# A change to a kernel

A Trainium2 kernel in Tile. Each change is traced through the code before it is run; then its result is given, and at the end why.

## The inputs

The reference program's inputs, by name, type and shape:

~~~text
x: float32 [16, 256, 256]
ctx_1024: float32 [16, 256, 256]
mask_BxS2_bk1: bool [16, 256]
L0_attn_A: float32 [64, 64]
L0_attn_Bm: float32 [256, 64]
L0_attn_W_imp: float32 [256, 64]
L0_attn_W_router: float32 [64, 256]
L0_attn_compress: float32 [64, 256, 128]
L0_attn_K: float32 [8192, 128]
L0_attn_V: float32 [8192, 256]
L0_xattn_Wq: float32 [256, 1024]
L0_xattn_Wkv: float32 [256, 2048]
L0_xattn_Wo: float32 [1024, 256]
L0_xattn_bo: float32 [256]
L0_ffn_controller: float32 [256, 32, 4]
L0_ffn_f1: float32 [256, 32, 4, 32]
L0_ffn_bias: float32 [32, 4, 32]
L0_ffn_f2: float32 [32, 4, 32, 256]
~~~

## The kernel

This version passes the check below.

~~~python
from contextlib import ExitStack
from functools import partial
import concourse.bass as bass
import concourse.tile as tile
from concourse import mybir
from concourse._compat import with_exitstack
F32 = mybir.dt.float32
FR = mybir.dt.float32r
BF = mybir.dt.bfloat16
U32 = mybir.dt.uint32
U8 = mybir.dt.uint8
AF = mybir.ActivationFunctionType
ALU = mybir.AluOpType
AX = mybir.AxisListType
PSUM = bass.MemoryType.PSUM
DRAM = bass.MemoryType.DRAM
B, S, D, T = 16, 256, 256, 4096
NT = T // 128
R, NC, NK, SD = 128, 64, 8192, 64
H, DH = 16, 64
NQ = 0
E5 = 148.4131591025766
EM5 = 0.006737946999085467
@with_exitstack
def decoder(ctx, tc, x, xT, cT, mT, A, AT, Bm, WiT, WrT, comp, KT, V, Wq, Wkv, Wo, bo,
            ctl, f1, fb, f2, ident, tie, bd4, out):
    nc = tc.nc
    vec, act, pool, pe, sp = nc.vector, nc.scalar, nc.gpsimd, nc.tensor, nc.sync
    def mm3(ps, lh, ll, rh, rl, start, stop):
        pe.matmul(ps, lh, rh, start=start, stop=False)
        pe.matmul(ps, lh, rl, start=False, stop=False)
        return pe.matmul(ps, ll, rh, start=False, stop=stop)
    cst = ctx.enter_context(tc.tile_pool(name="cst", bufs=1))
    dr = ctx.enter_context(tc.tile_pool(name="dr", bufs=1, space=DRAM))
    idt = cst.tile([128, 128], F32, name="idt")
    sp.dma_start(idt, ident)
    mhalf = cst.tile([128, 1], F32, name="mhalf")
    pool.memset(mhalf, -0.5)
    scd = dr.tile([128, 4096], F32, name="scd")
    wks = dr.tile([128, 2, 2, 2048], F32, name="wks")
    x1d = [dr.tile([256, D], F32, name=f"x1d{b}") for b in range(B)]
    x1td = [dr.tile([128, 2, S], F32, name=f"x1td{b}") for b in range(B)]
    khd = [dr.tile([2, 64, H, S], F32, name=f"khd{p}") for p in range(B // 2)]
    vsd = [dr.tile([512, 1024], F32, name=f"vsd{p}") for p in range(B // 2)]
    x2d = [dr.tile([256, D], F32, name=f"x2d{b}") for b in range(B)]
    pmd = [dr.tile([128, 256], F32, name=f"pmd{b}") for b in range(B)]
    qd = [dr.tile([4, 128, 512], F32, name=f"qd{b}") for b in range(NQ)]
    zd = [dr.tile([8, 256], F32, name=f"zd{m}") for m in range(2 * B)]
    def ln_stats(y, sm):
        st = sm.tile([128, 6], F32, name="ln_st", tag="ln_st")
        vec.bn_stats(st, y)
        mv = sm.tile([128, 2], F32, name="ln_mv", tag="ln_mv")
        vec.bn_aggr(mv, st)
        rs = sm.tile([128, 1], F32, name="ln_rs", tag="ln_rs")
        pool.tensor_scalar(rs, mv[:, 1:2], 1e-5, None, ALU.add)
        pool.tensor_tensor(rs, rs, mhalf, ALU.pow)
        return mv, rs
    def ln_apply(dst, y, st):
        vec.tensor_scalar(dst, y, st[0][:, 0:1], st[1], ALU.subtract, ALU.mult)
    def layernorm(dst, y, sm):
        ln_apply(dst, y, ln_stats(y, sm))
    def split(hdst, ldst, f):
        act.copy(hdst, f)
        pool.tensor_tensor(ldst, f, hdst, ALU.subtract)
    sc = cst.tile([128, 2, 128], F32, name="sc")
    xb = cst.tile([128, 2, 256], F32, name="xb")
    def load_xb(b):
        sp.dma_start(xb, xT[:, b * 256:(b + 1) * 256].rearrange("(c p) s -> p c s", p=128))
    def load_sc(b, src):
        v = src.rearrange("(q c b) (k r) -> c b q k r", c=2, b=B, r=128)
        return [sp.dma_start(sc[:, dc, :], v[dc, b]) for dc in range(2)][1]
    def routing(KTh, KTl):
        with ExitStack() as es:
            ent = lambda **k: es.enter_context(tc.tile_pool(**k))
            p1 = ent(name="p1", bufs=1)
            cp = ent(name="cmp", bufs=5)
            kp = ent(name="kst", bufs=2)
            ps_c = ent(name="ps_c", bufs=2, space=PSUM)
            ps_r = ent(name="ps_r", bufs=2, space=PSUM)
            ps_a = ent(name="ps_a", bufs=1, space=PSUM)
            ps_s = ent(name="ps_s", bufs=2, space=PSUM)
            bank = lambda p, tag: p.tile([128, 512], F32, name=tag, tag=tag)
            Tk = p1.tile([128, 2, 2, 64], F32, name="sq")
            for a in range(2):
                sp.dma_start(Tk[0:64, 0, a], A)
                sp.dma_start(Tk[0:64, 1, a], AT)
            for a in range(2):
                sp.dma_start(Tk[64:128, 0, a], A)
            bm = p1.tile([128, 2, 64], F32, name="bm")
            sp.dma_start(bm, Bm.rearrange("(c p) n -> p c n", p=128))
            wr = p1.tile([128, 2, 64], F32, name="wr")
            sp.dma_start(wr, WrT.rearrange("(c p) n -> p c n", p=128))
            xf = p1.tile([128, 8, 2, 512], F32, name="xf")
            xl = xf.rearrange("p g c t -> p (g c t)")
            for g in range(8):
                sp.dma_start(xf[:, g], xT[:, g * 512:(g + 1) * 512].rearrange("(c p) t -> p c t", p=128))
            wit = p1.tile([64, 256], F32, name="wit")
            sp.dma_start(wit, WiT)
            hpm = p1.tile([128, 2, 16, 32], F32, name="hpm")
            pool.memset(hpm, 0.0)
            w2 = p1.tile([128, 32], F32, name="w2")
            pool.memset(w2, 0.0)
            def load_comp(c, cf=None):
                if cf is None:
                    cf = cp.tile([128, 2048], F32, name="cf")
                sp.dma_start(cf, comp[:, c * 2048:(c + 1) * 2048])
                cfs.append(cf)
            cfs = []
            for c in range(5):
                load_comp(c)
            sq = [Tk]
            for k in range(7):
                t0 = sq[-1]
                ps = bank(ps_c, "chain")
                pe.matmul(ps[:, 0:128], t0[0:64, 1], t0[0:64, 0].rearrange("p a e -> p (a e)"), start=True, stop=True)
                pe.matmul(ps[:, 128:256], t0[0:64, 0], t0[0:64, 1].rearrange("p a e -> p (a e)"), start=True, stop=True)
                t1 = p1.tile([128, 2, 2, 64], F32, name=f"sq{k}")
                vec.tensor_copy(t1, ps[:, 0:256].rearrange("p (x a e) -> p x a e", x=2, a=2))
                sq.append(t1)
            sk = []
            for k in range(4):
                p, pp = sq[2 * k], sq[2 * k + 1]
                t = p1.tile([128, 2, 64], F32, name=f"sk{k}")
                ps = bank(ps_a, "hps")
                pe.matmul(ps[0:64, 0:64], pp[0:64, 1, 0], p[0:64, 0, 0], start=True, stop=True)
                act.copy(t[0:64, 0], ps[0:64, 0:64])
                act.copy(t[64:128, 0], pp[64:128, 0, 0])
                act.copy(t[0:64, 1], p[0:64, 0, 0])
                act.copy(t[64:128, 1], idt[64:128, 64:128])
                sk.append(t)
            u = p1.tile([128, 2048], F32, name="u0")
            for g in range(8):
                ps = bank(ps_s, "scp")
                for dc in range(2):
                    for a in range(2):
                        pe.matmul(ps[a * 64:(a + 1) * 64, 0:256], bm[:, dc, :], xf[:, g, dc, a::2],
                                  start=(dc == 0), stop=(dc == 1))
                (vec.tensor_copy if g % 2 else act.copy)(u[:, g * 256:(g + 1) * 256], ps[:, 0:256])
            hT = p1.tile([64, 16], F32, name="hT")
            last = {}
            u0 = u
            for k in range(4):
                n = 2048 >> (2 * k + 2)
                ps = bank(ps_a, "vps")
                v = u.rearrange("p (n f) -> p n f", f=4) if k < 3 else u.rearrange("p (n f) -> p n f", f=2)
                nh = 2 if k == 0 else 1
                for hf in range(nh):
                    m = slice(hf * n // nh, (hf + 1) * n // nh)
                    for l in range(2):
                        for a in range(2 if k < 3 else 1):
                            mm = pe.matmul(ps[a * 64:(a + 1) * 64, m] if k < 3 else ps[0:64, 0:16], sk[k][:, l, :],
                                      v[:, m, 2 * a + l] if k < 3 else v[:, :, l], start=(l == 0), stop=(l == 1))
                    last[k] = mm
                    if k < 3:
                        if hf == 0:
                            u = p1.tile([128, n], F32, name=f"u{k + 1}")
                            u1 = u if k == 0 else u1
                        vec.tensor_copy(u[:, m], ps[:, m])
                    else:
                        vec.tensor_copy(hT, ps[0:64, 0:16])
            er = p1.tile([128, NT, 64], F32, name="er")
            mx = p1.tile([128, NT], F32, name="mx")
            def prefer(g, after):
                rt = bank(ps_r, "rt")
                with tc.issue_after(after.ins):
                    for dc in range(2):
                        for a in range(2):
                            pe.matmul(rt[a * 64:(a + 1) * 64, :], wr[:, dc, :], xf[:, g * 2 + a, dc, :],
                                      start=(dc == 0), stop=(dc == 1))
                rs = p1.tile([128, 512], F32, name="rs", bufs=2)
                act.copy(rs, rt)
                rp = bank(ps_c, "chain")
                with tc.issue_after(after.ins):
                    for k in range(4):
                        pe.transpose(rp[:, k * 128:(k + 1) * 128], rs[:, k * 128:(k + 1) * 128], idt)
                rv = rp.rearrange("p (k a n) -> p a k n", a=2, n=64)
                m_ = mx[:, g * 8:g * 8 + 8].rearrange("p (a k) -> p a k", a=2)
                e_ = er[:, g * 8:g * 8 + 8, :].rearrange("p (a k) n -> p a k n", a=2)
                vec.tensor_reduce(m_, rv, AX.X, ALU.max)
                vec.tensor_tensor(e_, rv, m_.unsqueeze(3).broadcast_to([128, 2, 4, 64]), ALU.subtract)
                ex = act.activation(e_, e_, AF.Exp)
                vec.tensor_reduce(m_, e_, AX.X, ALU.add)
                return ex
            prefer(0, last[1])
            prefer(1, last[3])
            hpp = bank(ps_a, "hps")[:, 0:32].rearrange("p (c b) -> p c b", b=16)
            for dc in range(2):
                pe.matmul(hpp[:, dc, :], wit[:, dc * 128:(dc + 1) * 128], hT, start=True, stop=True)
            vec.tensor_copy(hpm.rearrange("p c (j i) q -> p c j (i q)", j=4)[:, :, :, 0:100:33],
                            hpp.rearrange("p c (j i) -> p c j i", i=4))
            ips = bank(ps_a, "vps")
            for i in range(4):
                for dc in range(2):
                    for j in range(4):
                        b = j * 4 + i
                        mm = pe.matmul(ips[j * 32:(j + 1) * 32, 0:256], hpm[:, dc, b, :], xf[:, b // 2, dc, (b % 2) * 256:(b % 2) * 256 + 256],
                                  start=(i == 0 and dc == 0), stop=(i == 3 and dc == 1), tile_position=(0, j * 32))
            nm = p1.tile([128, 1], F32, name="nm")
            vec.tensor_reduce(nm, ips[:, 0:256], AX.X, ALU.max)
            vec.tensor_scalar(nm, nm, -1.0, None, ALU.mult)
            il = u1[:, 0:256]
            ss = p1.tile([128, 1], F32, name="ss")
            act.activation(il, ips[:, 0:256], AF.Exp, bias=nm, accum_out=ss)
            load_comp(5, u0)
            prefer(2, mm)
            ex = prefer(3, mm)
            load_xb(0)
            load_comp(6, xl[:, 4096:6144])
            load_comp(7, xl[:, 6144:8192])
            for c in range(8):
                kf = kp.tile([128, 1024], F32, name="kf", bufs=3)
                sl = slice(c * 1024, c * 1024 + 1024)
                sp.dma_start(kf, KT[:, sl])
                with tc.issue_after(ex.ins):
                    act.copy(KTh[:, sl], kf)
                pool.tensor_tensor(KTl[:, sl], kf, KTh[:, sl], ALU.subtract)
            vec.reciprocal(mx, mx)
            tps = bank(ps_a, "hps")
            for hf in range(2):
                pe.transpose(tps[:, hf * 128:(hf + 1) * 128], il[:, hf * 128:(hf + 1) * 128], idt)
            vec.tensor_tensor(hpm.rearrange("p h (j i) q -> p h j (i q)", j=4)[:, :, :, 0:100:33],
                              tps[:, 0:256].rearrange("p (h j i) -> p h j i", h=2, j=4)[:, :, :, 0:4],
                              mx.rearrange("p (j i h) -> p h j i", h=2, i=4), ALU.mult)
            nps = bank(ps_a, "vps")
            for i in range(4):
                for hf in range(2):
                    for j in range(4):
                        b = j * 4 + i
                        pe.matmul(nps[j * 32:(j + 1) * 32, 0:64], hpm[:, hf, b, :], er[:, b * 2 + hf, :],
                                  start=(i == 0 and hf == 0), stop=(i == 3 and hf == 1), tile_position=(0, j * 32))
            nw = p1.tile([128, 2, 64], F32, name="nw")
            rn = p1.tile([128, 1], F32, name="rn")
            vec.tensor_reduce(rn, nps[:, 0:64], AX.X, ALU.add)
            vec.scalar_tensor_tensor(rn, ss, 1e-8, rn, ALU.mult, ALU.add)
            vec.reciprocal(rn, rn)
            vec.tensor_scalar(nw, nps[:, 0:64].unsqueeze(1).broadcast_to([128, 2, 64]), rn, None, ALU.mult)
            wps = bank(ps_a, "hps")
            pe.transpose(wps[:, 0:128], nw.rearrange("p a n -> p (a n)"), idt)
            for g in range(2):
                r = slice(g * 64, g * 64 + 64)
                vec.tensor_copy(w2[r, g * 16:g * 16 + 16].rearrange("n (j i) -> n j i", i=4),
                                wps[r, 0:128].rearrange("n (j q) -> n j q", j=4)[:, :, 0:4])
            for c in range(8):
                so = xl[:, c * 512:(c + 1) * 512]
                ps = bank(ps_s, "scp")
                for q in range(4):
                    pe.matmul(ps[q * 32:(q + 1) * 32, :], w2, cfs[c][:, q * 512:(q + 1) * 512], start=True, stop=True,
                              tile_position=(0, q * 32))
                if c % 2:
                    act.copy(so, ps)
                else:
                    vec.tensor_copy(so, ps)
                if c in (3, 7):
                    if c == 7:
                        load_sc(0, xl[:, 0:4096])
                    sl = slice(c * 512 - 1536, c * 512 + 512)
                    sp.dma_start(scd[:, sl], xl[:, sl])
    def layer_a(wqh, wql):
        with ExitStack() as es:
            ent = lambda **k: es.enter_context(tc.tile_pool(**k))
            kp = ent(name="a_k", bufs=1, side="right")
            KTh = kp.tile([128, NK], FR, name="KTh")
            KTl = kp.tile([128, NK], FR, name="KTl")
            routing(KTh, KTl)
            ssp = [ent(name=f"a_s{k}", bufs=1) for k in range(2)]
            wp = ent(name="a_w", bufs=2)
            gp = ent(name="a_g", bufs=12)
            tp = ent(name="a_t", bufs=1)
            sm = ent(name="a_sm", bufs=6)
            psS = ent(name="psS", bufs=2, space=PSUM)
            psP = ent(name="psP", bufs=2, space=PSUM)
            psQ = ent(name="psQ", bufs=1, space=PSUM)
            psT = ent(name="psT", bufs=1, space=PSUM)
            def evac(ps):
                f = tp.tile([128, 512], F32, name="sf", bufs=4)
                act.copy(f, ps)
                return f
            cts = [None]
            vw_ = {}
            def wkv_unit(c):
                f = tp.tile([128, 512], F32, name="sf", bufs=4)
                t = tp.tile([128, 2, 512], FR, name="st", bufs=1)
                dc, o = c // 4, (c % 4) * 512
                with tc.issue_after(scl[1].ins):
                    sp.dma_start(f, Wkv[dc * 128:(dc + 1) * 128, o:o + 512])
                with tc.issue_after(ev[0].ins):
                    split(t[:, 0, :], t[:, 1, :], f)
                sp.dma_start(wks[:, :, dc, o:o + 512], t.bitcast(F32))
            def wq_unit(c):
                f = tp.tile([128, 512], F32, name="sf", bufs=4)
                dc, o = c // 2, (c % 2) * 512
                sp.dma_start(f, Wq[dc * 128:(dc + 1) * 128, o:o + 512])
                split(wqh[:, dc, o:o + 512], wql[:, dc, o:o + 512], f)
            def load_pair(p):
                cth = tp.tile([128, 2, 512], FR, name="cth")
                ctl_ = tp.tile([128, 2, 512], FR, name="ctl")
                for dc in range(2):
                    f = tp.tile([128, 512], F32, name="sf", bufs=4)
                    sp.dma_start(f, cT[dc * 128:(dc + 1) * 128, p * 512:(p + 1) * 512])
                    split(cth[:, dc, :], ctl_[:, dc, :], f)
                cts[0] = cth, ctl_
            def k_unit(p, c):
                cth, ctl_ = cts[0]
                w = wp.tile([128, 2, 2, 128], FR, name="kw")
                sp.dma_start(w.bitcast(F32), wks[:, :, :, c * 128:(c + 1) * 128])
                ps = psP.tile([128, 512], F32, name="pj")
                for dc in range(2):
                    mm3(ps, w[:, 0, dc, :], w[:, 1, dc, :], cth[:, dc, :], ctl_[:, dc, :], dc == 0, dc == 1)
                f = evac(ps).rearrange("q (b s) -> q b s", b=2)
                for hp in range(2):
                    sp.dma_start(khd[p][:, :, 2 * c + hp, :].rearrange("b d s -> d b s"), f[hp * 64:(hp + 1) * 64])
            def v_unit(p, c, tt):
                cth, ctl_ = cts[0]
                if tt == 0:
                    vw_[c] = wp.tile([128, 2, 2, 256], FR, name="vw")
                    sp.dma_start(vw_[c].bitcast(F32), wks[:, :, :, 1024 + c * 256:1280 + c * 256])
                w = vw_[c]
                ps = psP.tile([128, 512], F32, name="pj")
                for k in range(2):
                    tk = slice(tt * 256 + k * 128, tt * 256 + k * 128 + 128)
                    for dc in range(2):
                        mm3(ps[:, k * 256:(k + 1) * 256], cth[:, dc, tk], ctl_[:, dc, tk],
                            w[:, 0, dc, :], w[:, 1, dc, :], dc == 0, dc == 1)
                f = evac(ps)
                sp.dma_start(vsd[p][tt * 256:(tt + 1) * 256, c * 256:(c + 1) * 256].rearrange("(k q) n -> q k n", q=128),
                             f.rearrange("q (k n) -> q k n", k=2))
            def make_q(b):
                if b:
                    load_xb(b)
                    scl[b] = load_sc(b, scd)
                ps = psQ.tile([128, 512], F32, name="pq")
                for dc in range(2):
                    pe.matmul(ps[:, 0:256], sc[:, dc, :], xb[:, dc, :], start=(dc == 0), stop=(dc == 1))
                qh = tp.tile([128, 256], FR, name="qh", bufs=2)
                ql = tp.tile([128, 256], FR, name="ql", bufs=2)
                qf = tp.tile([128, 256], F32, name="qf")
                act.copy(qf, ps[:, 0:256])
                split(qh, ql, qf)
                qs[b] = qh, ql
            sqr = 1.0 / (float(R) ** 0.5)
            qs, s_, g_, y_, scl, ev, sl_, x1T = {}, {}, {}, {}, {}, {}, {}, {}
            def score_chunk(n, c):
                qh, ql = qs[n // 2]
                tk = slice((n % 2) * 128, (n % 2) * 128 + 128)
                if c == 0:
                    s_[n] = ssp[n % 2].tile([128, NK], F32, name="s")
                ps = psS.tile([128, 1024], F32, name="ss")
                for k in range(2):
                    o = slice(c * 1024 + k * 512, c * 1024 + k * 512 + 512)
                    sl_[n, c] = mm3(ps[:, k * 512:(k + 1) * 512], qh[:, tk], ql[:, tk], KTh[:, o], KTl[:, o], True, True)
                ev[n] = act.copy(s_[n][:, c * 1024:(c + 1) * 1024], ps)
            def topk_max(n):
                s = s_[n]
                m8 = sm.tile([128, 8], F32, name="m8")
                vec.max(m8, s)
                w = sm.tile([128, 8], F32, name="w")
                nm = sm.tile([128, 1], F32, name="nm")
                act.mul(nm, m8[:, 0:1], -sqr)
                sw = sm.tile([128, 1], F32, name="sw")
                act.activation(w, m8, AF.Exp, bias=nm, scale=sqr, accum_out=sw)
                g_[n] = m8, w, sw
            def topk_index(n):
                m8, w, sw = g_[n]
                i8 = sm.tile([128, 8], U32, name="i8")
                vec.max_index(i8, m8, s_.pop(n))
                vec.reciprocal(sw, sw)
                act.activation(w, w, AF.Copy, scale=sw)
                gs = []
                for k in range(8):
                    g = gp.tile([128, D], F32, name="g")
                    pool.indirect_dma_start(out=g, out_offset=None, in_=V,
                                            in_offset=bass.IndirectOffsetOnAxis(ap=i8[:, k:k + 1], axis=0))
                    gs.append(g)
                g_[n] = gs, w
            def load_x(n):
                y_[n] = tp.tile([128, D], F32, name="y", bufs=3)
                sp.dma_start(y_[n], x[n * 128:n * 128 + 128, :])
            def combine(n):
                gs, w = g_.pop(n)
                y = y_[n]
                if n == N - 1:
                    for k in range(8):
                        vec.scalar_tensor_tensor(y, gs[k], w[:, k:k + 1], y, ALU.mult, ALU.add)
                else:
                    for k in range(8):
                        act.activation(gs[k], gs[k], AF.Copy, scale=w[:, k:k + 1])
                        if k:
                            pool.tensor_tensor(gs[0], gs[0], gs[k], ALU.add)
                    pool.tensor_tensor(y, y, gs[0], ALU.add)
                sq = gs[1]
                st = sm.tile([128, 4], F32, name="lst")
                act.activation(sq, y, AF.Copy, scale=-1.0 / D, accum_out=st[:, 0:1])
                act.activation(sq, y, AF.Square, bias=st[:, 0:1], accum_out=st[:, 1:2])
                pool.tensor_scalar(st[:, 1:2], st[:, 1:2], 1.0 / D, 1e-5, ALU.mult, ALU.add)
                pool.tensor_tensor(st[:, 1:2], st[:, 1:2], mhalf, ALU.pow)
                act.activation(st[:, 2:3], st[:, 0:1], AF.Copy, scale=st[:, 1:2])
                y_[n] = y, st
            def finish(n):
                b, tt = n // 2, n % 2
                tk = slice(tt * 128, tt * 128 + 128)
                y, st = y_.pop(n)
                act.activation(y, y, AF.Identity, scale=st[:, 1:2], bias=st[:, 2:3])
                sp.dma_start(x1d[b][tk, :], y)
                ps = psT.tile([128, 512], F32, name="pt")
                for dc in range(2):
                    pe.transpose(ps[:, dc * 128:(dc + 1) * 128], y[:, dc * 128:(dc + 1) * 128], idt)
                f = tp.tile([128, 2, 128], F32, name="x1f", bufs=1)
                act.copy(f, ps[:, 0:256].rearrange("p (c t) -> p c t", c=2))
                sp.dma_start(x1td[b][:, :, tk], f)
            def q_unit(b, g):
                if g == 0:
                    f = tp.tile([128, 512], F32, name="sf", bufs=4)
                    sp.dma_start(f, x1td[b].rearrange("p c t -> p (c t)"))
                    x1T[b] = [tp.tile([128, 2, 256], FR, name=f"x1T{l}", bufs=1) for l in range(2)]
                    split(*x1T[b], f.rearrange("p (c t) -> p c t", c=2))
                xh, xl = x1T[b]
                ps = psP.tile([128, 512], F32, name="pj")
                for c in range(2):
                    w = slice((2 * g + c) * 128, (2 * g + c) * 128 + 128)
                    for dc in range(2):
                        mm3(ps[:, c * 256:(c + 1) * 256], wqh[:, dc, w], wql[:, dc, w], xh[:, dc, :], xl[:, dc, :], dc == 0, dc == 1)
                sp.dma_start(qd[b][g], evac(ps))
            make_q(0)
            for c in range(8):
                score_chunk(0, c)
            make_q(1)
            N = 2 * B
            nq = [0]
            qpos = lambda n: () if n < 5 or n >= N or nq[0] >= 4 * NQ else (4,) if n >= 40 else (4,)
            for n in range(N + 2):
                fill = []
                if n < N:
                    topk_max(n)
                    if n == 0:
                        for c in range(8):
                            wkv_unit(c)
                    if 1 <= n < 5:
                        wq_unit(n - 1)
                    if n % 4 == 0:
                        load_pair(n // 4)
                    p, r = n // 4, n % 4
                    units = [partial(k_unit, p, c) for c in range(8)]
                    for c in range(4):
                        units[4 * c + 2:4 * c + 2] = [partial(v_unit, p, c, 0), partial(v_unit, p, c, 1)]
                    o = (0, 3, 7, 11, 16)
                    fill = units[o[r]:o[r + 1]]
                for c in range(8):
                    if n + 1 < N:
                        score_chunk(n + 1, c)
                    if fill and c in (1,2,3,5,7):
                        g = sl_.get((n + 1 - 0, c))
                        with tc.issue_after(g.ins) if g else ExitStack():
                            fill.pop(0)()
                    if c in qpos(n):
                        with tc.issue_after(sl_[n + 1, c].ins) if n + 1 < N else ExitStack():
                            q_unit(*divmod(nq[0], 4))
                        nq[0] += 1
                    if c == 5:
                        if 0 <= n - 2 < N:
                            finish(n - 2)
                        if 0 <= n - 1 < N:
                            load_x(n - 1)
                        if n < N:
                            topk_index(n)
                while fill:
                    fill.pop(0)()
                if 0 <= n - 1 < N:
                    combine(n - 1)
                if n % 2 == 1 and (n + 1) // 2 + 1 < B:
                    make_q((n + 1) // 2 + 1)
    def layer_b(wqh, wql):
        with ExitStack() as es:
            ent = lambda **k: es.enter_context(tc.tile_pool(**k))
            lp = ent(name="b_l", bufs=3, side="right")
            ep = ent(name="b_e", bufs=4, side="right")
            e1 = ent(name="b_e1", bufs=2)
            cb = ent(name="b_c", bufs=1)
            ez = ent(name="b_ez", bufs=7)
            up = ent(name="b_u", bufs=3)
            cw = ent(name="b_cw", bufs=1)
            op = ent(name="b_o", bufs=2)
            sm = ent(name="b_sm", bufs=2)
            psE = ent(name="psE", bufs=4, space=PSUM)
            psA = ent(name="psA", bufs=2, space=PSUM)
            psQ = ent(name="psQ", bufs=1, space=PSUM)
            psO = ent(name="psO", bufs=1, space=PSUM)
            mu = cb.tile([128, 2, 16], U8, name="mu")
            sp.dma_start(mu, mT.rearrange("(c p) b -> p c b", p=128))
            ub = cb.tile([128, 2, 16], F32, name="ub")
            vec.tensor_copy(ub, mu)
            vec.tensor_scalar(ub, ub, E5 - EM5, EM5, ALU.mult, ALU.add)
            vts = []
            for k in range(2):
                vts.append(cb.tile([128, 2, 512], F32, name=f"v{k}"))
            on = cb.tile([128, 2, 32], F32, name="on")
            pool.memset(on, 0.0)
            for r in range(2):
                pool.memset(on[:, r, r * 16:r * 16 + 16], 1.0)
            qk, uz_, o_, x1_, z_, x1T, es_ = {}, {}, {}, {}, {}, {}, {}
            def load_batch(b):
                xh = e1.tile([128, 2, 256], FR, name="x1Th")
                xl = e1.tile([128, 2, 256], FR, name="x1Tl")
                xf = e1.tile([128, 2, 256], F32, name="x1Tf", bufs=1)
                sp.dma_start(xf, x1td[b])
                split(xh, xl, xf)
                x1T[b] = xh, xl
            def load_x1(b):
                x1 = op.tile([128, 2, D], F32, name="x1", bufs=3)
                sp.dma_start(x1, x1d[b].rearrange("(c p) d -> p c d", p=128))
                pool.tensor_tensor(x1, x1, bob.unsqueeze(1).broadcast_to([128, 2, D]), ALU.add)
                x1_[b] = x1
            def load_quarter(i):
                b, g = i // 4, i % 4
                p, k = b // 2, b % 2
                if g == 0 and b >= NQ:
                    load_batch(b)
                hs = slice(g * 4, g * 4 + 4)
                rows = slice(0, 64), slice(64, 128)
                k1 = lp.tile([128, 4, 256], FR, name="k1")
                k2 = lp.tile([128, 2, 256], FR, name="k2")
                kf = lp.tile([128, 4, 256], F32, name="kf", bufs=2)
                kg = lp.tile([128, 2, 256], F32, name="kg", bufs=2)
                kh = lp.tile([128, 2, 256], FR, name="kh", bufs=1)
                for hp in range(2):
                    sp.dma_start(kf[rows[hp]], khd[p][k, :, hs, :])
                for hp in range(2):
                    sp.dma_start(kg[rows[hp]], khd[p][k, :, g * 4 + hp:g * 4 + 4:2, :])
                act.copy(k1, kf)
                split(kh, k2, kg)
                q1 = lp.tile([128, 2, 2, 256], FR, name="q1")
                if b < NQ:
                    ps = lp.tile([128, 512], F32, name="qf", bufs=2)
                    sp.dma_start(ps, qd[b][g])
                else:
                    xh, xl = x1T[b]
                    ps = psQ.tile([128, 512], F32, name="pq")
                    for c in range(2):
                        w = slice((2 * g + c) * 128, (2 * g + c) * 128 + 128)
                        for dc in range(2):
                            mm3(ps[:, c * 256:(c + 1) * 256], wqh[:, dc, w], wql[:, dc, w], xh[:, dc, :], xl[:, dc, :], dc == 0, dc == 1)
                pv = ps.rearrange("p (c s) -> p c s", c=2)
                for hp in range(2):
                    act.copy(q1[rows[hp], hp], pv[rows[hp]])
                for hp in range(2):
                    vec.tensor_tensor(q1[rows[1 - hp], hp], pv[rows[hp]], q1[rows[hp], hp], ALU.subtract)
                qk[i] = q1, k1, k2
            def load_v(m):
                b, g = m // 2, m % 2
                p, o = b // 2, (b % 2) * 256
                sp.dma_start(vts[m % 2], vsd[p][o:o + 256, g * 512:(g + 1) * 512].rearrange("(c j) n -> j c n", j=128))
            def scores(m, pr):
                b = m // 2
                q1, k1, k2 = qk[2 * m + pr // 2]
                pq = pr % 2
                e = ep.tile([128, 1024], F32, name="e")
                pss = [psE.tile([128, 2, 256], F32, name=f"sps{a}", bufs=2) for a in range(2)]
                for jc in range(2):
                    j = slice(jc * 128, jc * 128 + 128)
                    for hp in range(2):
                        pe.matmul(pss[hp][:, jc, :], k1[:, pq * 2 + hp, j], q1[:, hp, pq, :], start=True, stop=False)
                    for hp in range(2):
                        hs = slice(hp * 64, hp * 64 + 64)
                        pe.matmul(pss[hp][:, jc, :], k2[hs, pq, j], q1[hs, hp, pq, :], start=False, stop=True)
                for hp in range(2):
                    act.activation(e.rearrange("p (c a s) -> p a c s", c=2, a=2)[:, hp], pss[hp], AF.Exp, scale=DH ** -0.5)
                for jc in range(2):
                    w = e[:, jc * 512:(jc + 1) * 512]
                    vec.tensor_scalar(w, w, ub[:, jc, b:b + 1], EM5, ALU.min, ALU.max)
                es = ez.tile([128, 512], F32, name="es")
                pool.tensor_tensor(es, e[:, 0:512], e[:, 512:1024], ALU.add)
                return e, es
            def weigh(m, pr, e, es):
                v = vts[m % 2]
                if pr == 0:
                    uz_[m] = up.tile([128, 4, 256], F32, name="uz")
                    es_[m] = []
                es_[m].append(es)
                av = psA.tile([128, 512], F32, name="av")
                for jc in range(2):
                    for hp in range(2):
                        h = pr * 2 + hp
                        pe.matmul(av[hp * 64:(hp + 1) * 64, 0:256], v[:, jc, h * 64:(h + 1) * 64],
                                  e[:, jc * 512 + hp * 256:jc * 512 + hp * 256 + 256], start=(jc == 0), stop=(jc == 1))
                if pr == 3:
                    for r in range(2):
                        for q in range(4):
                            pe.matmul(av[q * 32:(q + 1) * 32, 256:512], on[:, r, :],
                                      es_[m][q % 2 * 2 + r][:, (q // 2) * 256:(q // 2) * 256 + 256],
                                      start=(r == 0), stop=(r == 1), tile_position=(0, q * 32))
                act.copy(uz_[m][:, pr, :], av[:, 0:256])
                if pr == 3:
                    es_.pop(m)
                    zr = up.tile([128, 256], F32, name="zr", bufs=2)
                    vec.reciprocal(zr, av[:, 256:512])
                    sp.dma_start(zd[m], zr[0:128:16, :])
                    z_[m] = op.tile([128, 4, 256], F32, name="rz", bufs=2)
                    for hp in range(2):
                        sp.dma_start(z_[m][hp * 64:hp * 64 + 64].rearrange("p a s -> p (a s)"),
                                     zd[m][hp * 4:hp * 4 + 4, :].rearrange("(o a) s -> o (a s)", o=1).broadcast_to([64, 1024]))
            def norm(m):
                oh = op.tile([128, 4, 256], FR, name="oh", bufs=3)
                ol = op.tile([128, 4, 256], FR, name="ol", bufs=3)
                of = op.tile([128, 4, 256], F32, name="of", bufs=1)
                vec.tensor_tensor(of, uz_.pop(m), z_.pop(m), ALU.mult)
                split(oh, ol, of)
                o_[m] = oh, ol
            tl_ = {}
            def tail(b, qt):
                x1 = x1_[b]
                halves = [o_[2 * b], o_[2 * b + 1]]
                if qt == 0:
                    tl_[b] = [op.tile([128, 2, 256], FR, name="x2Th", bufs=1), op.tile([128, 2, 256], FR, name="x2Tl", bufs=1)], []
                ts_ = slice(qt * 128, qt * 128 + 128)
                ps = psO.tile([128, 512], F32, name="po")
                for c in range(8):
                    oh, ol = halves[c // 4]
                    mm3(ps[:, 0:256], oh[:, c % 4, ts_], ol[:, c % 4, ts_], woh[:, c, :], wol[:, c, :], c == 0, c == 7)
                y = op.tile([128, D], F32, name="y")
                vec.tensor_tensor(y, ps[:, 0:256], x1[:, qt, :], ALU.add)
                layernorm(y, y, sm)
                tl_[b][1].append(y)
            def tail_t(b, qt):
                x2T, ys = tl_[b]
                y = ys[qt]
                ts_ = slice(qt * 128, qt * 128 + 128)
                sp.dma_start(x2d[b][ts_, :], y)
                pt = psO.tile([128, 512], F32, name="po")
                for dc in range(2):
                    pe.transpose(pt[:, dc * 128:(dc + 1) * 128], y[:, dc * 128:(dc + 1) * 128], idt)
                ptv = pt[:, 0:256].rearrange("p (c t) -> p c t", c=2)
                act.copy(x2T[0][:, :, ts_], ptv)
                vec.tensor_tensor(x2T[1][:, :, ts_], ptv, x2T[0][:, :, ts_], ALU.subtract)
            def tail_r(b):
                x2T, _ = tl_.pop(b)
                ps = psO.tile([128, 512], F32, name="po")
                for dc in range(2):
                    mm3(ps[:, 0:256], cth[:, dc, :], ctl_[:, dc, :], x2T[0][:, dc, :], x2T[1][:, dc, :], dc == 0, dc == 1)
                lg = op.tile([128, 8, 32], F32, name="lg", bufs=1)
                vec.tensor_tensor(lg, ps[:, 0:256].rearrange("p (g t) -> p g t", t=32),
                                  tieb.unsqueeze(1).broadcast_to([128, 8, 32]), ALU.add)
                gm = sm.tile([128, 8], F32, name="gm")
                vec.tensor_reduce(gm, lg, AX.X, ALU.max)
                vec.tensor_tensor(lg, lg, gm.unsqueeze(2).broadcast_to([128, 8, 32]), ALU.is_equal)
                sp.dma_start(pmd[b], lg.rearrange("p g t -> p (g t)"))
            M = 2 * B
            pend = []
            jobs = {}
            for m in range(M):
                jobs.setdefault(4 * m + 10, []).append(partial(norm, m))
            for b in range(B):
                for k, f in enumerate((partial(tail, b, 0), partial(tail, b, 1), partial(tail_t, b, 0), partial(tail_t, b, 1),
                                       partial(tail_r, b))):
                    jobs.setdefault(8 * b + 15 + k, []).append(f)
            for i in range(2):
                load_quarter(i)
            load_v(0)
            for i in range(4 * M + 20):
                m, pr = i // 4, i % 4
                if i == 3:
                    cth = cw.tile([128, 2, 128], FR, name="cth")
                    ctl_ = cw.tile([128, 2, 128], FR, name="ctl")
                    f = e1.tile([128, 1024], F32, name="e")
                    fv = f[:, 0:256].rearrange("p (c n) -> p c n", c=2)
                    sp.dma_start(fv, ctl.rearrange("(c p) n -> p c n", p=128))
                    act.copy(cth, fv)
                    vec.tensor_tensor(ctl_, fv, cth, ALU.subtract)
                    bob = cw.tile([128, D], F32, name="bob")
                    sp.dma_start(bob, bo.rearrange("(a d) -> a d", a=1).broadcast_to([128, D]))
                    tieb = cw.tile([128, 32], F32, name="tieb")
                    sp.dma_start(tieb, tie.rearrange("(a d) -> a d", a=1).broadcast_to([128, 32]))
                    woh = cw.tile([128, 8, 256], FR, name="woh")
                    wol = cw.tile([128, 8, 256], FR, name="wol")
                    for c in range(2):
                        f = e1.tile([128, 1024], F32, name="e")
                        fv = f.rearrange("p (c n) -> p c n", c=4)
                        sp.dma_start(fv, Wo[c * 512:(c + 1) * 512, :].rearrange("(c p) n -> p c n", p=128))
                        act.copy(woh[:, 4 * c:4 * c + 4, :], fv)
                        vec.tensor_tensor(wol[:, 4 * c:4 * c + 4, :], fv, woh[:, 4 * c:4 * c + 4, :], ALU.subtract)
                if i % 8 == 7 and i // 8 < B:
                    load_x1(i // 8)
                if i % 2 == 0 and i // 2 + 2 < 2 * M:
                    load_quarter(i // 2 + 2)
                if pr == 2 and m + 1 < M:
                    load_v(m + 1)
                if m < M:
                    pend.append((m, pr) + scores(m, pr))
                if len(pend) > 2 or (m >= M and pend):
                    weigh(*pend.pop(0))
                for j in jobs.pop(i, []):
                    j()
    def layer_f():
        with ExitStack() as es:
            ent = lambda **k: es.enter_context(tc.tile_pool(**k))
            dps = [ent(name=f"f_d{eh}", bufs=1, side="right") for eh in range(2)]
            pp = ent(name="f_p", bufs=1, side="right")
            wa = ent(name="f_a", bufs=3)
            wk = ent(name="f_w", bufs=4)
            sm = ent(name="f_sm", bufs=3)
            dd = ent(name="f_dd", bufs=1)
            psX = ent(name="psX", bufs=4, space=PSUM)
            psT = ent(name="psT", bufs=2, space=PSUM)
            psI = ent(name="psI", bufs=2, space=PSUM)
            m4 = wa.tile([128, 4], F32, name="m4", bufs=1)
            sp.dma_start(m4, bd4)
            fbt = wa.tile([128, 32], F32, name="fbt", bufs=1)
            sp.dma_start(fbt, fb)
            pm_, x2_, xs_, dsp_, dd_, w_, y_ = {}, {}, {}, {}, {}, {}, {}
            def load_x2(b):
                x2_[b] = wa.tile([128, 2, D], F32, name="x2")
                sp.dma_start(x2_[b], x2d[b].rearrange("(c p) d -> p c d", p=128))
            def disp(h, ehs, i):
                t = h * 16 + i
                b, c = t // 2, t % 2
                tk = slice(c * 128, c * 128 + 128)
                if i == 0:
                    for eh in ehs:
                        dsp_[h, eh] = dps[eh].tile([128, 2, 64, 64], F32, name="dsp")
                if c == 0:
                    if b not in pm_:
                        pm_[b] = pp.tile([128, 256], F32, name=f"pm{b}")
                        sp.dma_start(pm_[b], pmd[b])
                    load_x2(b)
                xs = wa.tile([128, 2, D], FR, name="xs")
                split(xs[:, 0], xs[:, 1], x2_[b][:, c])
                n = 64 * len(ehs)
                er = slice(ehs[0] * 64, ehs[0] * 64 + n)
                pt = psT.tile([128, 512], F32, name="pt")
                pe.transpose(pt[:, 0:n], pm_[b][er, tk], idt[er, er])
                bdt = wa.tile([128, 4, 128], FR, name="bdt", bufs=2)
                bd_ = bdt.rearrange("p g e -> p (g e)")[:, 0:4 * n].rearrange("p (g e) -> p g e", g=4)
                vec.tensor_tensor(bd_, pt[:, 0:n].unsqueeze(1).broadcast_to([128, 4, n]),
                                  m4.unsqueeze(2).broadcast_to([128, 4, n]), ALU.mult)
                if len(ehs) == 1:
                    ps = psX.tile([128, 2, 256], F32, name="px")
                    pss = [ps[:, dc] for dc in range(2)]
                else:
                    pss = [psX.tile([128, 512], F32, name="px") for dc in range(2)]
                for dc in range(2):
                    for hl in range(2):
                        pe.matmul(pss[dc], xs[:, hl, dc * 128:(dc + 1) * 128], bd_.rearrange("p g e -> p (g e)"),
                                  start=(hl == 0), stop=(hl == 1))
                if len(ehs) == 1:
                    src = ps.rearrange("p c (g e) -> p c e g", g=4)
                    dst = dsp_[h, ehs[0]][:, :, :, i * 4:i * 4 + 4]
                    if i % 2:
                        vec.tensor_copy(dst, src)
                    else:
                        act.copy(dst, src)
                else:
                    for dc in range(2):
                        for eh in range(2):
                            src = pss[dc].rearrange("p (g e) -> p e g", g=4)[:, eh * 64:eh * 64 + 64]
                            dst = dsp_[h, eh][:, dc, :, i * 4:i * 4 + 4]
                            if dc and i % 4:
                                vec.tensor_copy(dst, src)
                            else:
                                act.copy(dst, src)
            def load_w(h, k2):
                f1t = wk.tile([128, 2, 256], F32, name="f1t")
                sp.dma_start(f1t, f1[:, k2 * 256:(k2 + 1) * 256].rearrange("(c p) n -> p c n", p=128))
                f2t = wk.tile([128, 2, D], F32, name="f2t")
                sp.dma_start(f2t, f2[k2 * 256:(k2 + 1) * 256, :].rearrange("(c p) n -> p c n", p=128))
                w_[h, k2] = f1t, f2t
            def ffn(h, k2):
                eh = k2 // 8
                dsp = dsp_[h, eh]
                if k2 == 0:
                    dd_[h] = dd.tile([128, 64, D], F32, name="dd")
                f1t, f2t = w_.pop((h, k2))
                ps = psI.tile([128, 2, 64], F32, name="pi", padded_shape=[128, 2, 256])
                for c in range(2):
                    for e in range(4):
                        o = c * 128 + e * 32
                        for dc in range(2):
                            pe.matmul(ps[e * 32:(e + 1) * 32, c, :], f1t[:, dc, o:o + 32],
                                      dsp[:, dc, (k2 % 8) * 8 + c * 4 + e, :], start=(dc == 0), stop=(dc == 1),
                                      tile_position=(0, e * 32))
                inn = wk.tile([128, 2, 64], F32, name="inn", bufs=2)
                bd = wk.tile([128, 2, 2, 4, 32], F32, name="bd", bufs=2)
                for c in range(2):
                    act.activation(inn[:, c], ps[:, c, :], AF.Relu, bias=fbt[:, k2 * 2 + c:k2 * 2 + c + 1])
                    vec.tensor_tensor(bd[:, c], inn[:, c].rearrange("p (g a) -> p a g", a=2).unsqueeze(2).broadcast_to([128, 2, 4, 32]),
                                      m4.unsqueeze(1).unsqueeze(3).broadcast_to([128, 2, 4, 32]), ALU.mult)
                it = wk.tile([128, 2, 2, D], F32, name="it", bufs=3)
                for c in range(2):
                    pq = psX.tile([128, 512], F32, name="px")
                    for gh in range(2):
                        pe.matmul(pq[:, gh * 256:(gh + 1) * 256], bd[:, c, gh].rearrange("p e g -> p (e g)"), f2t[:, c, :],
                                  start=True, stop=True)
                    src = pq.rearrange("p (a d) -> p a d", a=2)
                    if c:
                        act.copy(it[:, c], src)
                    else:
                        vec.tensor_copy(it[:, c], src)
                    kb = k2 * 2 + c
                    sp.dma_start(dd_[h][kb * 4:kb * 4 + 4], it[:, c])
            def combine(h, j):
                b = h * 8 + j
                load_x2(b)
                y = wk.tile([128, 2, D], F32, name="y", bufs=3)
                ps = psT.tile([128, 512], F32, name="pt")
                for c in range(2):
                    for g in range(4):
                        o = c * 128 + g * 32
                        pe.matmul(ps[g * 32:(g + 1) * 32, c * 256:c * 256 + 256], pm_[b][:, o:o + 32],
                                  dd_[h][:, j * 8 + c * 4 + g, :], start=True, stop=True, tile_position=(0, g * 32))
                vec.tensor_tensor(y, ps.rearrange("p (c d) -> p c d", c=2), x2_[b], ALU.add)
                mv = sm.tile([128, 2, 2], F32, name="f_mv")
                for c in range(2):
                    st = sm.tile([128, 6], F32, name="f_st")
                    vec.bn_stats(st, y[:, c])
                    vec.bn_aggr(mv[:, c], st)
                rs = sm.tile([128, 2, 2], F32, name="f_rs")
                pool.tensor_scalar(rs[:, :, 0], mv[:, :, 1], 1e-5, None, ALU.add)
                pool.tensor_tensor(rs[:, :, 0], rs[:, :, 0], mhalf.broadcast_to([128, 2]), ALU.pow)
                pool.tensor_tensor(rs[:, :, 1], mv[:, :, 0], rs[:, :, 0], ALU.mult)
                pool.tensor_scalar(rs[:, :, 1], rs[:, :, 1], -1.0, None, ALU.mult)
                y_[b] = y, rs
            def store(h, j):
                b = h * 8 + j
                y, rs = y_.pop(b)
                for c in range(2):
                    act.activation(y[:, c], y[:, c], AF.Identity, scale=rs[:, c, 0:1], bias=rs[:, c, 1:2])
                sp.dma_start(out[b * 256:(b + 1) * 256, :].rearrange("(c p) d -> p c d", p=128), y)
            def comb(h, f=None):
                for j in range(9):
                    if j < 8:
                        combine(h, j)
                    if j:
                        store(h, j - 1)
                    if f:
                        f(j)
            ws = [(h, k) for h in range(2) for k in range(16)]
            nw = 0
            def run(h, k):
                nonlocal nw
                while nw < min(len(ws), h * 16 + k + 4):
                    load_w(*ws[nw])
                    nw += 1
                ffn(h, k)
            for i in range(16):
                disp(0, (0, 1), i)
            for k in range(8):
                run(0, k)
            for k in range(8, 16):
                run(0, k)
                disp(1, (0,), k - 8)
            comb(0, lambda j: disp(1, (0,), 8 + j) if j < 8 else None)
            for k in range(8):
                run(1, k)
                disp(1, (1,), 2 * k)
                disp(1, (1,), 2 * k + 1)
            for k in range(8, 16):
                run(1, k)
            comb(1)
    with tc.tile_pool(name="wq", bufs=1, side="right") as qp:
        wqh = qp.tile([128, 2, 1024], FR, name="wqh")
        wql = qp.tile([128, 2, 1024], FR, name="wql")
        layer_a(wqh, wql)
        layer_b(wqh, wql)
    layer_f()
def kernel(x, ctx_1024, mask_BxS2_bk1, L0_attn_A, L0_attn_Bm, L0_attn_W_imp, L0_attn_W_router, L0_attn_compress,
           L0_attn_K, L0_attn_V, L0_xattn_Wq, L0_xattn_Wkv, L0_xattn_Wo, L0_xattn_bo, L0_ffn_controller,
           L0_ffn_f1, L0_ffn_bias, L0_ffn_f2):
    import numpy as np
    import concourse.bacc as bacc
    from concourse.bass_utils import run_bass_kernel_spmd
    a = lambda v: np.asarray(v)
    x2 = a(x).reshape(T, D)
    host = {
        "x": x2,
        "xT": x2.T,
        "cT": a(ctx_1024).reshape(T, D).T,
        "mT": a(mask_BxS2_bk1).T,
        "A": a(L0_attn_A),
        "AT": a(L0_attn_A).T,
        "Bm": a(L0_attn_Bm),
        "WiT": a(L0_attn_W_imp).T,
        "WrT": a(L0_attn_W_router).T,
        "comp": a(L0_attn_compress).reshape(NC, 2, 4, 8, 512).transpose(1, 0, 3, 2, 4).reshape(128, 128 * 128),
        "KT": a(L0_attn_K).T,
        "V": a(L0_attn_V),
        "Wq": a(L0_xattn_Wq),
        "Wkv": a(L0_xattn_Wkv),
        "Wo": a(L0_xattn_Wo),
        "bo": a(L0_xattn_bo),
        "ctl": a(L0_ffn_controller).reshape(D, 128),
        "f1": a(L0_ffn_f1).reshape(D, 4096),
        "fb": a(L0_ffn_bias).reshape(32, 128).T,
        "f2": a(L0_ffn_f2).reshape(4096, D),
        "ident": np.eye(128, dtype=np.float32),
        "tie": np.linspace(0.0, 1e-06, 32, dtype=np.float32),
        "bd4": np.repeat(np.eye(4, dtype=np.float32), 32, axis=0),
    }
    nc = bacc.Bacc("TRN2", target_bir_lowering=False, num_devices=1)
    arrays, args = {}, []
    for name, v in host.items():
        v = np.ascontiguousarray(v)
        arrays[f"in_{name}_dram"] = v
        args.append(nc.dram_tensor(f"in_{name}_dram", v.shape, mybir.dt.from_np(v.dtype), kind="ExternalInput").ap())
    args.append(nc.dram_tensor("out_0_dram", (T, D), F32, kind="ExternalOutput").ap())
    with tile.TileContext(nc, schedule_with_timeline_sim=True) as tc:
        decoder(tc, *args)
    r = run_bass_kernel_spmd(nc, [arrays], core_ids=[0])
    return r.results[0]["out_0_dram"].reshape(B, S, D)
~~~

## The check

Each version is built for the chip and then run in the instruction-level simulator with its race detector on. The run must end, and the outputs must be finite and agree with the reference within bounds. A version can fail by a data race, a semaphore race, a deadlock, NaN or inf, wrong values, a read of memory that it has not written, or a refusal by the build. The simulator fills memory that was never written with NaN and refuses most reads of bytes that still belong to an earlier tile. Tile gives a tile its slot at its first write; tiles of one tag take their slots in the order in which the code first writes them, while other ready work may be reordered; a deadlock over slots is found when the kernel is built.

## Change 1, to the kernel above

~~~diff
--- before.py
+++ after.py
@@ -18,7 +18,7 @@
 NT = T // 128
 R, NC, NK, SD = 128, 64, 8192, 64
 H, DH = 16, 64
-NQ = 0
+NQ = 9
 E5 = 148.4131591025766
 EM5 = 0.006737946999085467
 @with_exitstack
@@ -426,7 +426,7 @@
             make_q(1)
             N = 2 * B
             nq = [0]
-            qpos = lambda n: () if n < 5 or n >= N or nq[0] >= 4 * NQ else (4,) if n >= 40 else (4,)
+            qpos = lambda n: () if n < 9 or n >= N or nq[0] >= 4 * NQ else ((0,6),(0,6),(0,),())[n % 4]
             for n in range(N + 2):
                 fill = []
                 if n < N:
@@ -525,7 +525,7 @@
                     sp.dma_start(kf[rows[hp]], khd[p][k, :, hs, :])
                 for hp in range(2):
                     sp.dma_start(kg[rows[hp]], khd[p][k, :, g * 4 + hp:g * 4 + 4:2, :])
-                act.copy(k1, kf)
+                vec.tensor_copy(k1, kf)
                 split(kh, k2, kg)
                 q1 = lp.tile([128, 2, 2, 256], FR, name="q1")
                 if b < NQ:
~~~

### Trace

1. The hunks, in order.
   - `NQ = 9`: `qd` becomes nine DRAM tiles `[4,128,512]`. `q_unit` becomes live, using `x1T0`/`x1T1` and `sf` in `a_t` and bank tag `pj`. In layer_b the branch `b < NQ` takes over, with new tag `qf`, bufs=2.
   - `qpos`: starts at n = 9 and emits at chunks `((0,6),(0,6),(0,),())[n % 4]`.
   - `vec.tensor_copy(k1, kf)`: the cast into `k1` moves from ScalarE to VectorE.

2. Space in layer_a, which has about 208 KiB (224 KiB minus 16 KiB) per partition by the Trainium skill's SBUF page.
   - KTh, KTl and the two `s` tiles are 131072. `a_w` is 4096+8192 = 12288, and `a_g` is 12288.
   - `a_t` is sf 8192, st 4096, cth 4096, ctl 4096, qh 2048, ql 2048, qf 1024, y 3072, x1f 1024, plus new x1T 4096 = 33792.
   - `a_sm` is about 1152, wq 16384, cst 3616.
   - The sum is 210592, so it fits by about 2,200.

3. Space in layer_b.
   - `b_l` is 12288+6144+8192+4096+2048+12288, plus new qf 4096 = 49152.
   - `b_e` 16384, `b_e1` 18432, `b_c` 8608, `b_ez` 14336, `b_u` 14336, `b_cw` 19584, `b_o` 50176, `b_sm` 256, wq 16384, cst 3616.
   - The sum is 211264, so it fits by about 1,600. No refusal for space follows.

4. Are the inputs of `q_unit` ready? `wq_unit(n - 1)` runs at n = 1..4 and fills all four slices of `wqh`/`wql`, before n = 9. `x1td[b]` comes from `finish(2b)` and `finish(2b+1)`, traced at trips 2b+2 and 2b+3. Batch 0 is used at n = 9 and written at trips 2 and 3. These reads have earlier writers.

5. Slots of `x1T`: bufs=1, reallocated at g == 0 once the four units of the previous batch are traced. `sf` has four slots. In `q_unit`, `f` is split and then freed, and the evac tile is freed by its store. Readers precede the next writer in code order, so no slot cycle appears. `sl_[n + 1, c]` exists because `score_chunk(n + 1, c)` runs first in the same c trip, and n = 31 emits nothing (31 % 4 = 3). `pj` uses banks from the existing `psP` pool, so no bank is added.

6. How many units are emitted? Each call does `nq[0] += 1`, and nine batches need 4 × 9 = 36. With N = 32, the eligible n are 9..31.
   - First trips: n = 9 gives c = 0 and 6, so nq = 2; n = 10 gives nq = 3; n = 11 gives none.
   - Middle trips: 12 and 13 give two each and 14 gives one, so nq = 8; after 19 it is 13, after 23 it is 18, after 27 it is 23.
   - Last trips: 28 gives 25, 29 gives 27, 30 gives 28, 31 none. At 32 and 33 `n >= N` returns `()`.
   - The final count is 28.

7. Check by residue: n%4 = 0 has 12,16,20,24,28, five trips, 10 units. n%4 = 1 has 9,13,17,21,25,29, six trips, 12 units. n%4 = 2 has 10,14,18,22,26,30, 6 units. The total is again 28. `divmod(27, 4)` = (6, 3), so `qd[0]` to `qd[6]` are complete, while `qd[7]` and `qd[8]` get no write.

8. Does anything else fill the remainder? The only writer of `qd` is `sp.dma_start(qd[b][g], evac(ps))` inside `q_unit`, and its only call is under `if c in qpos(n)`. No drain loop like `while fill` exists for `nq`.

9. Does layer_b read them? For i = 28..35, `b, g = i // 4, i % 4` gives b = 7 and 8. `if b < NQ:` is true for 7 < 9, so `sp.dma_start(ps, qd[b][g])` reads `qd[7][0]` first. `load_batch` is skipped for those b, so no recomputation replaces it. The read meets DRAM bytes never written, NaN in the simulator, on every schedule.

10. Remaining places.
    - For b = 0..6, `ps` is an SBUF F32 tile of the same 512 columns as the former PSUM tile. Layout matches: `q_unit` puts c at `c*256`, and `pv` splits `(c s)` likewise.
    - `vec.tensor_tensor(q1[rows[1 - hp], hp], pv[rows[hp]], q1[rows[hp], hp], ...)` now has two SBUF inputs, both starting at partition 0 or both at 64. The quadrant hazard of the Trainium skill's VectorE page does not arise.
    - `vec.tensor_copy(k1, kf)` writes an FR tile from F32 in SBUF over 128 partitions, and Tile orders it before the matmuls that read `k1`. This closes.

11. Weighing: spaces, slots, layouts and engines hold. The emission schedule supplies 28 of 36 units, and layer_b reads `qd[7]` and `qd[8]` without a writer. That is certain on every schedule and is met at the load itself, before NaN could reach an output. The forecast is a read of unwritten memory.

Verdict before the run: it reads memory that it has not written, or goes out of bounds (chance of passing: 2 in 100).

### Result

The version produced NaN or inf.

~~~text
NonfiniteError: qd7_153 has 65536 nan elements, 100%
~~~

## Trying a fix

Steps 6 to 9 found it: `qd7_153` is `qd[7]`, and 65536 = 128 × 512 is one quarter, `qd[7][0]`, NaN throughout. A repair must supply all 36 units; lengthening `qpos` keeps the nine batches that `NQ = 9` asks for.

~~~diff
--- before.py
+++ after.py
@@ -427,5 +427,5 @@
             N = 2 * B
             nq = [0]
-            qpos = lambda n: () if n < 9 or n >= N or nq[0] >= 4 * NQ else ((0,6),(0,6),(0,),())[n % 4]
+            qpos = lambda n: () if n < 9 or n >= N or nq[0] >= 4 * NQ else ((0,6),(0,6),(0,6),(0,))[n % 4]
             for n in range(N + 2):
                 fill = []
~~~

Trips 9 to 31 now offer 10 + 12 + 12 + 6 = 40 places, and the test on `nq[0]` stops at 36, reached at n = 29. Batch 8 starts at n = 27, after `finish(17)` at trip 19. No tile is added, so the space totals stand. The added units share `pj`, `sf` and `x1T` slots in code order; a slot deadlock or a second hidden fault is the small remaining risk. Chance of passing: 90 in 100.

The patched version passed the check.

The run confirms that 36 units suffice and that the patched version passes in the simulator; it was not run on a chip. The patch cures the fault and keeps `NQ = 9`, giving up the change's idle `n % 4 == 3` trips and single-unit `n % 4 == 2` trips. That the NaN quarter is `qd[7][0]` is likely, since the message names no quarter. The sentence that a repair must supply all 36 units holds only while `NQ` stays 9: `NQ = 7` would ask for just the 28 units that change 1 emits. That, or a drain loop after the trips, should also do (neither was run). The `k1` hunk was not tested alone.

## Why change 1 failed

The deciding rule is that each query quarter which `b < NQ` makes layer_b read needs a write in layer_a. It comes from the code; the NaN fill is the check's. The first kernel was protected by `NQ = 0`, which sends every batch to the recomputation. A chip would be harmed too (not run): arbitrary DRAM contents would serve as queries.

The trace in hindsight. The cause was right, down to the buffer, but the check reports it as NaN where step 11 forecast "a read of unwritten memory"; step 9 had already said those bytes are "NaN in the simulator". Steps 6 and 7 decided it by counting two ways; steps 8 and 9 closed it. The byte sums recount to 210592 and 211264, with about 2,200 and 1,600 left.

The first result settles that the build accepts the version and that `qd7` is the tile reported. It leaves open whether the ScalarE to VectorE move of the `k1` cast holds past the failure; the patched version keeps that move for all batches and passes. Step 5's reason that n = 31 emits nothing, its residue, belongs to change 1; in the patched version the guard on `nq[0]` has already stopped the schedule.

To carry over. When a change precomputes work in one phase on a hand-written schedule for a later phase to read, count the emitted units over all trips against the number the reader's condition demands, and look for a drain of the remainder.
